# A change to a kernel

A Trainium2 kernel in raw Bass for eight cores. Each change is traced through the code before it is run; then its result is given, and at the end why.

## The inputs

The reference program's inputs, by name, type and shape, before any split over the cores:

~~~text
x: float32 [16, 128, 256]
ctx_512: float32 [16, 128, 64]
L0_xattn_Wc: float32 [256, 256]
L0_xattn_bc: float32 [256]
L0_ffn_gate_w: float32 [8, 256]
L0_ffn_w1: float32 [8, 256, 176]
L0_ffn_w3: float32 [8, 256, 176]
L0_ffn_w2: float32 [8, 176, 256]
L0_ffn_sw1: float32 [256, 352]
L0_ffn_sw3: float32 [256, 352]
L0_ffn_sw2: float32 [352, 256]
L1_ffn_router_w: float32 [256, 32]
L1_ffn_router_bias: float32 [32]
L1_ffn_w_gate: float32 [32, 256, 128]
L1_ffn_w_up: float32 [32, 256, 128]
L1_ffn_w_down: float32 [32, 128, 256]
L1_ffn_sw_gate: float32 [256, 256]
L1_ffn_sw_up: float32 [256, 256]
L1_ffn_sw_down: float32 [256, 256]
L2_xattn_Wq: float32 [256, 256]
L2_xattn_Wkv_expand: float32 [512, 64]
L2_xattn_Wout: float32 [256, 256]
L2_ffn_w_gate_up: float32 [2048, 256]
L2_ffn_w_proj: float32 [256, 1024]
L3_ffn_gate_w: float32 [8, 256]
L3_ffn_gate_bias: float32 [8]
L3_ffn_shared_gw: float32 [704, 256]
L3_ffn_shared_dw: float32 [256, 352]
L3_ffn_up_w: float32 [8, 352, 256]
L3_ffn_down_w: float32 [8, 256, 176]
~~~

## The kernel

This version passes the check below. Parts that the changes do not touch are left out, as marked.

~~~python
from collections import namedtuple
from contextlib import ExitStack
import numpy as np
import concourse.bass as bass
from concourse import mybir
from concourse.alu_op_type import AluOpType as ALU
F32 = mybir.dt.float32
F32R = mybir.dt.float32r
BF16 = mybir.dt.bfloat16
ACT = mybir.ActivationFunctionType
AX = mybir.AxisListType.X
CORES = 8
P = 128
NT = 2
T = NT * P
D = 256
KD = D // P
CD = 64
UNITS = 2 * NT
# ... lines 20 to 23 left out
ROUTED_SCALE = 2.5
BANK = 512
class Attention:
    def __init__(self, name, index, d, ng, own_kv, src, to_x, stats, keys, step):
        self.name, self.index, self.d, self.ng, self.slot = name, index, d, ng, P // ng
        self.own_kv = own_kv
        self.src, self.to_x = src, to_x
        self.stats = stats
        self.keys = keys
        self.rows = 3 * d
# ... lines 34 to 36 left out
        self.unit, self.step = UNITS * index, step
ATT = {
# ... lines 39 to 43 left out
def order(ng):
    res = [("T", 0, 0), ("K", 3, 0), ("F", 0, 0), ("F", 0, 1), ("T", 1, 0), ("K", 1, 0)]
# ... lines 46 to 60 left out
def with_others(stages, others, start, every=1):
    res = []
# ... lines 63 to 66 left out
def with_quant(stages, chunks, start):
# ... lines 68 to 70 left out
    at = [start + round(j * (len(stages) - 1 - start) / n) for j in range(n)]
    res = []
# ... lines 73 to 79 left out
N_GU = KD * 2 * 8 * P
# ... lines 81 to 92 left out
EI = 176
SHARED = 2 * EI
HIDDEN = SHARED + 8 * EI
NB8 = -(-HIDDEN // P)
HPAD = NB8 * P
NB32 = 34
NBQ = 8
W_UP, W_DOWN, W_C = KD * P, 2 * KD * P, 2 * KD * P + D
class Experts:
    def __init__(self, blocks, step, w, stats, route):
        self.n, self.step, self.w, self.stats, self.route = blocks, step, w, stats, route
F0 = Experts(NB8, 0, 0, 1, 0)
F1 = Experts(NB32, NB8, NB8, 3, 1)
F2 = Experts(NBQ, NB8 + NB32, None, 5, None)
F3 = Experts(NB8, NB8 + NB32 + NBQ, NB8 + NB32, 7, 2)
FFN = {"F0": F0, "F1": F1, "F2": F2, "F3": F3}
NW = 2 * NB8 + NB32
IDLE_START, IDLE_KEYS, IDLE_ATT = 9, 3, 18
IDLE_TURN = {"F0": 13, "F1": 6, "wq": 13, "F2": 13, "F3": 6}
# ... lines 112 to 118 stand in the diff
LW_C = sum(LIN_N[k] * LIN_K[k] for k in LIN_N)
TURNS = ["wc", "F0", "F1", "wq", "wout", "F2", "F3"]
TURN_LN = {"F0": 1, "F1": 3, "wq": 4, "F2": 5, "F3": 7}
PRODUCTS = ["wc", "F0", "F1", "wq", "wout", "F3"]
ROUTER = {"F0": "gate0", "F1": "router1", "F3": "gate3"}
FIRST_TILE_EARLY = ("F1", "F3")
KEYS1_AT = 3
KEYS2_AT = 4
KEYS2_UNITS = range(KEYS2_AT + 4, KEYS2_AT + 4 + 3 * UNITS, 3)
SEMAPHORES = (
# ... lines 129 to 138 stand in the diff
QUANT_AT = {F0: (range(KEYS1_AT, KEYS1_AT + 2 * TQ_F0, 2), 0),
            F1: (range(KEYS2_UNITS[-1] + 3, KEYS2_UNITS[-1] + 3 + 4 * TQ_F1, 4), TQ_F0 + TQ_A1)}
QUANT_STEPS = (("Qa", 0), ("Qg", 2), ("Qs", 2), ("Qw", 3), ("Qk", 3), ("Qd", 4), ("Qo", 5))
def ge(eng, semaphore, value):
    if value > 0:
        eng.wait_ge(semaphore, value)
def build(nc, x, ctx, lw, bias_c, bias_r, bias_g, wb, qw, out):
    stack = ExitStack()
    with stack:
        def sb(name, shape, dt=F32, where=stack):
            return where.enter_context(nc.sbuf_tensor(name, shape, dt))
        X = sb("X", [P, NT, D])
# ... lines 151 to 153 left out
        XT = sb("XT", [P, 2, KD, T], F32R)
# ... lines 155 to 158 left out
        IDENT = sb("IDENT", [P, P])
# ... lines 160 to 167 left out
        BG = sb("BG", [P, 8])
        ST6 = sb("ST6", [P, NT, 6])
        MV = sb("MV", [P, NT, 2])
        VE = sb("VE", [P, NT])
# ... lines 172 to 178 stand in the diff
        RI = sb("RI", [P, NT])
        RD = sb("RD", [P, 2, 16])
        ON = sb("ON", [P, 2, P])
        QX = sb("QX", [P, UNITS, BANK], F32R)
        KS1 = {"A1": sb("KS1_A1", [P, UNITS, 4 * P], F32R)}
        VU = {"A1": sb("VU_A1", [P, UNITS, 4, 36])}
        WQ = sb("WQ", [P, N_GU + NBQ * D], F32R)
# ... lines 186 to 190 left out
            KS1["A0"] = sb("KS1_A0", [P, UNITS, 2 * P], F32R, first_keys)
            VU["A0"] = sb("VU_A0", [P, UNITS, 2, 34], F32, first_keys)
        KS2 = sb("KS2", [P, UNITS, 4, 2, P], F32R)
        VU["A2"] = sb("VU_A2", [P, UNITS, 8, 34])
        with ExitStack() as att_stack:
            QXT1 = sb("QXT1", [P, 2, BANK], F32R, att_stack)
            QXT2 = sb("QXT2", [P, 2, BANK], F32R, att_stack)
# ... lines 198 to 212 stand in the diff
        def step_of(idx):
            return idx if idx < F3.w else idx + NBQ
        def turn_at(name):
            return NT * TURNS.index(name)
        def turn_bank(name, t):
            return B[(6 if name in FFN else 0) + t]
        def xn_at(name):
            return NT * list(TURN_LN).index(name)
        def mm_at(name):
            return sum(1 if p in FFN else NT for p in PRODUCTS[:PRODUCTS.index(name)])
# ... lines 223 to 229 stand in the diff
            return S.wlo, idx + 1 - sum(1 for i in LOW_BY_DVE if i < idx)
        def tokens(t):
            return bass.ts(t, P)
        def slots(view, a):
# ... lines 234 to 239 left out
        def quant_stages(f, i):
            if f not in QUANT_AT:
                return []
            steps, first = QUANT_AT[f]
# ... lines 244 to 248 left out
        def _(sp):
            sp.dma_start(X[:, 0], x[0]).then_inc(S.ld_x0, 16)
            sp.dma_start(CTX[:], ctx.rearrange("b p d -> p b d")).then_inc(S.ld_c, 16)
            sp.dma_start(X[:, 1], x[1]).then_inc(S.ld_x1, 16)
            def weights(idx):
                if idx >= RAW:
                    sp.wait_ge(*low_done(idx - RAW))
                sp.dma_start(WS[:, idx % RAW], wb[idx]).then_inc(WSEM[idx % RAW], 16)
            def quant_load(c):
                ge(sp, S.q_w, c - 1)
                sp.dma_start(QA[:, c % 2], qw[:, bass.ts(c, TQ_C)]).then_inc((S.ld_q0, S.ld_q1)[c % 2], 16)
            for idx in range(RAW):
                weights(idx)
            sp.dma_start(LWRAW[:], lw).then_inc(S.ld_lw, 16)
            for dst, src in ((BC, bias_c), (BR, bias_r), (BG, bias_g)):
                n = src.shape[0]
                sp.dma_start(dst[:], src.rearrange("(a n) -> a n", a=1).to_broadcast([P, n])).then_inc(S.ld_b, 16)
            for idx in range(RAW, NW):
                weights(idx)
                if idx == FIRST_SPLIT - 1:
                    sp.wait_ge(S.lwl, 1)
                    quant_load(0)
                    quant_load(1)
                for c in range(2, N_TQ):
# ... lines 273 to 277 left out
                    elif before < BEFORE_A2:
                        after = F1.w + QUANT_AT[F1][0][before - TQ_F0 - TQ_A1] + 3 + AHEAD + RAW
                    else:
                        after = F1.w + F1.n - 1 + AHEAD + RAW
# ... lines 282 to 288 stand in the diff
        @block.gpsimd
        def _(pool):
            made = [0]
            def const(ins):
                ins.then_inc(S.const, 1)
                made[0] += 1
                pool.wait_ge(S.const, made[0])
            def identity():
                const(nc.gpsimd.memset(IDENT[:], 0.0))
                nc.gpsimd.affine_select(out=IDENT[:], in_=IDENT[:], compare_op=ALU.not_equal, fill=1.0, base=0,
                                        pattern=[[-1, P]], channel_multiplier=1).then_inc(S.ident, 1)
                const(nc.gpsimd.memset(HALF[:], -0.5))
            def causal_masks():
                for n, (held, of_query, of_key) in enumerate(((KK, 1, -1), (AO, -1, 1))):
# ... lines 303 to 305 left out
                    nc.gpsimd.affine_select(out=view, in_=view, compare_op=ALU.is_ge, fill=NEG, base=0,
                                            pattern=[[0, 4], [of_key, P]], channel_multiplier=of_query).then_inc(S.mask, 1)
# ... lines 308 to 322 left out
            def own_values_zero():
                a = ATT["A2"]
                pool.wait_ge(S.o, UNITS)
# ... lines 326 to 331 left out
            def own_keys(n):
                a, b, u, k = ATT["A2"], n // 2, n % 2, n % 2
                src, dst = heads(KK[:, b, bass.ts(u, P)], a), slots(KU[:, k], a)
                if n == 0:
                    pool.wait_ge(S.kt, 2)
                    pool.wait_ge(S.kv_mm, NT)
                    nc.gpsimd.memset(KU[:].bitcast(F32), -1.0).then_inc(S.pad, 1)
                    pool.wait_ge(S.pad, 4)
                pool.wait_ge(S.kv_out, b + 1)
                ge(pool, S.ku_t, n - 1)
                nc.gpsimd.tensor_copy(dst[:, :, :, 0:a.d], src)
                nc.gpsimd.tensor_copy(dst[:, :, :, a.d:2 * a.d], src).then_inc(S.ku_hi, 1)
                pool.wait_ge(S.ku_hi, n + 1)
                nc.gpsimd.tensor_tensor(dst[:, :, :, 2 * a.d:3 * a.d], src, dst[:, :, :, 0:a.d].bitcast(F32),
                                        ALU.subtract).then_inc(S.ku, 1)
            def query_pads(a):
                ge(pool, S.rq, a.unit)
                for n in range(UNITS):
                    last = nc.gpsimd.memset(slots(QX[:, n], a)[:, :, :, a.rows:].bitcast(F32), 0.0)
                last.then_inc(S.qpad, 1)
            def split_low(idx):
# ... lines 353 to 362 stand in the diff
                    pool.wait_ge(S.q_k, c + 1)
                    pool.wait_ge(S.q_w, c + 1)
                    nc.gpsimd.tensor_tensor(QS[:, k], QK[:, k], QW[:, k], ALU.subtract).then_inc(S.q_d, 1)
                    pool.wait_ge(S.q_d, c + 1)
                    nc.gpsimd.tensor_tensor(QK[:, k], QW[:, k], QS[:, k], ALU.add).then_inc(S.q_r, 1)
            def group_ones():
                nc.gpsimd.memset(GROUP[:], 0.0).then_inc(S.group, 1)
                for g in range(P // TQ_G):
# ... lines 371 to 380 stand in the diff
                            own_keys(KEYS2_UNITS.index(i))
            identity()
            query_pads(ATT["A0"])
            zero_keys("A0")
# ... lines 385 to 391 left out
            nc.gpsimd.tensor_tensor(LW[:, 1], LWRAW[:], LW[:, 0].bitcast(F32), ALU.subtract).then_inc(S.lwl, 1)
            pool.wait_ge(S.ld_b, 3 * 16)
            pool.wait_ge(S.qh, UNITS)
            for t in range(NT):
                nc.gpsimd.tensor_tensor(X[:, t], X[:, t], BC[:], ALU.add).then_inc(S.wcb, 1)
# ... lines 397 to 409 stand in the diff
                quant(stage, c)
                if (stage, c) == ("O", 1):
                    root(3, 0)
            root(3, 1)
            experts(F1)
            query_pads(ATT["A2"])
            for t in range(NT):
                root(4, t)
            for stage, c, _ in ORDER["A2"]:
# ... lines 419 to 424 stand in the diff
            query_pads(ATT["A3"])
            for t in range(NT):
# ... lines 427 to 433 stand in the diff
            def split_high(idx):
                act.wait_ge(WSEM[idx % RAW], 16 * (idx // RAW + 1))
                if idx >= RING:
                    act.wait_ge(S.dn, step_of(idx - RING) + 1)
                nc.scalar.copy(WH[:, idx % RING], WS[:, idx % RAW]).then_inc(S.whi, 1)
# ... lines 439 to 447 left out
            def first_silu():
                act.wait_ge(S.ones, 1)
                nc.scalar.activation(ONE_SILU[:], ONES[:], ACT.Silu)
            def high(name):
                for t in range(NT):
                    act.wait_ge(S.ln_t, turn_at(name) + t + 1)
                    nc.scalar.copy(XT[:, 0, :, tokens(t)], turn_bank(name, t)[:, 0:D].rearrange("p (c q) -> p c q", c=KD)).then_inc(S.ln_hi, 1)
            def query_high(a, xbase, n):
                b, u = n // 2, n % 2
                if n == 0:
                    act.wait_ge(S.qpad, a.index + 1)
# ... lines 459 to 461 left out
                else:
                    act.wait_ge(S.ln_out, out_at("wq") + b + 1)
                    src = AO[:, b, bass.ts(u, P)]
                nc.scalar.copy(slots(QX[:, n], a)[:, :, :, 2 * a.d:3 * a.d], heads(src, a)).then_inc(S.qhi, 1)
# ... lines 466 to 479 left out
            def attention(a, xbase=None):
# ... lines 481 to 483 left out
                for stage, n, s in ORDER[a.name]:
# ... lines 485 to 512 left out
                    if stage == "M":
                        act.wait_ge(S.mask, 2)
                        nc.scalar.copy((MQ, MK)[n][:], (KK, AO)[n][:].rearrange("p t d -> p (t d)")).then_inc(S.mask, 1)
            def exponentials(f):
                if f is F0:
                    act.wait_ge(S.re, 1)
                    nc.scalar.activation(R8[1][:], R8[0][:], ACT.Exp).then_inc(S.ep, 1)
                else:
                    act.wait_ge(S.ln_out, out_at("F1" if f is F1 else "F3") + 1)
                    n = 32 if f is F1 else 8
                    nc.scalar.activation((RT if f is F1 else R8)[0][:], LG[:, :, 0:n], ACT.Exp).then_inc(S.ep, 1)
            def own_keys(at):
                if at == 0:
                    act.wait_ge(S.kv_t, 1)
                    nc.scalar.copy(XTC[:, 0], B[6][0:CD, 0:T]).then_inc(S.kv_hi, 1)
                if at == 3:
                    a = ATT["A2"]
                    act.wait_ge(S.vu, 3)
                    for t in range(NT):
                        act.wait_ge(S.kv_mm, t + 1)
                        of_v = B[6 + t][:, D:].rearrange("p (u g j d) -> p u g j d", u=2, g=a.ng, j=4)
                        for u in range(2):
                            for g in range(a.ng):
                                c = g * (a.d + 1)
                                nc.scalar.copy(VU["A2"][:, 2 * t + u, 4 * g:4 * g + 4, c:c + a.d], of_v[:, u, g])
                        nc.scalar.copy(KK[:, t], B[6 + t][:, 0:D]).then_inc(S.kv_out, 1)
                if at + KEYS2_AT - 4 in KEYS2_UNITS:
                    n = KEYS2_UNITS.index(at + KEYS2_AT - 4)
                    act.wait_ge(S.ku_t, n + 1)
                    act.wait_ge(S.pad, 3)
                    a = ATT["A2"]
                    for g in range(a.ng):
                        row = slice(g * a.slot, (g + 1) * a.slot)
                        last = nc.scalar.copy(KS2[row, n, :, g], B[6 + n % 2][row].rearrange("p (j k) -> p j k", j=4))
                    last.then_inc(S.k2own, 1)
            def experts(f):
                def silu(i):
                    n = f.step + i
                    act.wait_ge(S.gate, n + 1)
                    ge(act, S.mul, n - 2)
# ... lines 553 to 573 stand in the diff
                    for stage, c in quant_stages(f, i):
# ... lines 575 to 582 stand in the diff
            high("wc")
# ... lines 584 to 594 stand in the diff
            high("F2")
            experts(F2)
            attention(ATT["A3"], 2 * UNITS)
            high("F3")
# ... lines 599 to 601 left out
        def _(dve):
            linked = [0]
            def link(ins):
                ins.then_inc(S.chain, 1)
                linked[0] += 1
                dve.wait_ge(S.chain, linked[0])
            def stats(k, t):
                n = NT * k + t
                nc.vector.bn_stats(ST6[:, t], X[:, t]).then_inc(S.bn, 1)
                dve.wait_ge(S.bn, n + 1)
                nc.vector.bn_aggr(MV[:, t], ST6[:, t]).then_inc(S.ag, 1)
                dve.wait_ge(S.ag, n + 1)
                nc.vector.tensor_scalar(VE[:, t:t + 1], MV[:, t, 1:2], LN_EPS, None, ALU.add).then_inc(S.ve, 1)
            def normalise(k, t, cols, signal):
                dve.wait_ge(S.rs, NT * k + t + 1)
                nc.vector.tensor_scalar(XN[:, t, cols], X[:, t, cols], MV[:, t, 0:1], RS[:, t:t + 1],
                                        ALU.subtract, ALU.mult).then_inc(signal, 1)
            def keys(name):
# ... lines 620 to 627 left out
                nc.vector.tensor_tensor(kx[:, :, 2 * a.d:3 * a.d], of_ctx, kx[:, :, 0:a.d].bitcast(F32),
                                        ALU.subtract).then_inc(S.kx, 1)
            def turn(name):
# ... lines 631 to 633 left out
                for t in range(NT):
# ... lines 635 to 637 left out
                    hi = XT[:, 0, :, tokens(t)]
                    nc.vector.tensor_tensor(XT[:, 1, :, tokens(t)], turn_bank(name, t)[:, 0:D].rearrange("p (c q) -> p c q", c=KD),
                                            hi.bitcast(F32), ALU.subtract).then_inc(S.ln_lo, 1)
            def product(name, stats_of=None):
                for t in range(NT):
                    dve.wait_ge(S.ln_mm, mm_at(name) + t + 1)
                    got = B[2 + t][:, 0:D]
# ... lines 645 to 652 left out
            def logits(f):
# ... lines 654 to 657 left out
                got = B[5][:, 0:NT * n].rearrange("p (t n) -> p t n", t=NT)
                nc.vector.tensor_scalar(LG[:, :, 0:n], got, 1.0 if f is F0 else -1.0, None, ALU.mult).then_inc(S.ln_out, 1)
                if f is F0:
                    dve.wait_ge(S.ln_out, out_at(name) + 1)
# ... lines 662 to 680 left out
            def route_of_8(f, part):
                r0, r1, r5 = R8[0][:], R8[1][:], R8[5][:]
                soft = f is F0
                if part == 0:
                    logits(f)
                    if soft:
                        of_all = LG[:, :, 0:8]
                        link(nc.vector.tensor_reduce(R1[:], of_all, AX, ALU.max))
                        nc.vector.tensor_tensor(r0, of_all, R1[:].unsqueeze(2).to_broadcast([P, NT, 8]),
                                                ALU.subtract).then_inc(S.re, 1)
                if part == 1:
                    dve.wait_ge(S.ep, f.route + 1)
                    if soft:
                        total = share(r1, 8)
                        link(nc.vector.tensor_tensor(r0, r1, total, ALU.mult))
                    else:
                        inverse_of_one_more(r0)
                        link(nc.vector.tensor_tensor(r1, r0, BG[:].unsqueeze(1).to_broadcast([P, NT, 8]), ALU.add))
                    largest(r0 if soft else r1, 2)
                if part == 2:
# ... lines 701 to 718 stand in the diff
                four = biased.rearrange("p t (g i) -> p t g i", i=4)
                if part == 0:
                    logits(f)
                if part == 1:
                    dve.wait_ge(S.ep, f.route + 1)
# ... lines 724 to 742 left out
                    link(nc.vector.tensor_scalar(masked, masked, 0.0, None, ALU.add))
                    largest(masked, 8)
                    mark(masked, biased, masked)
                if part == 5:
# ... lines 747 to 753 stand in the diff
                if a.src == "x":
                    normalise(a.stats, b, cols, S.axn)
                    src = heads(XN[:, b, cols], a)
                    nc.vector.tensor_scalar(qx[:, :, :, 0:a.d], heads(X[:, b, cols], a), MV[:, b, 0:1], RS[:, b:b + 1],
                                            ALU.subtract, ALU.mult).then_inc(S.qh, 1)
                else:
                    src = heads(AO[:, b, cols], a)
                    dve.wait_ge(S.ln_out, out_at("wq") + b + 1)
                    nc.vector.tensor_copy(qx[:, :, :, 0:a.d], src).then_inc(S.qh, 1)
                dve.wait_ge(S.qh, a.unit + n + 1)
                nc.vector.tensor_tensor(qx[:, :, :, a.d:2 * a.d], src, qx[:, :, :, 0:a.d].bitcast(F32),
                                        ALU.subtract).then_inc(S.qlo, 1)
            def quant(stage, c, bank):
                k = c % 2
                if stage == "Qs":
                    dve.wait_ge(S.q_sum, c + 1)
                    ge(dve, S.q_r, c - 1)
                    nc.vector.tensor_scalar(QS[:, k], bank[:], 1.0 / TQ_G, 1e-8, ALU.mult, ALU.max).then_inc(S.q_s, 1)
                if stage == "Qk":
# ... lines 773 to 778 left out
                    nc.vector.tensor_tensor(QK[:, k], QK[:, k], QG[:, k], ALU.mult).then_inc(S.q_k, 1)
                if stage == "Qd":
                    dve.wait_ge(S.q_k, c + 1)
                    dve.wait_ge(S.q_w, c + 1)
                    nc.vector.tensor_tensor(QS[:, k], QK[:, k], QW[:, k], ALU.subtract).then_inc(S.q_d, 1)
                    dve.wait_ge(S.q_d, c + 1)
                    nc.vector.tensor_tensor(QK[:, k], QW[:, k], QS[:, k], ALU.add).then_inc(S.q_r, 1)
            def attention(a, to_stats=None):
                dve.wait_ge(S.qpad, a.index + 1)
# ... lines 788 to 790 left out
                for stage, n, s in ORDER[a.name]:
# ... lines 792 to 801 left out
                    if stage == "O":
                        b, cols = n // 2, bass.ts(n % 2, P)
                        if a.to_x and n == 2:
                            dve.wait_ge(S.qhi, a.unit + 2)
# ... lines 806 to 808 left out
                        got = bank[:, 0:4 * a.m].rearrange("p (j g c) -> p j g c", j=4, g=a.ng)
                        rd = RD[:, n % 2, 0:4 * a.ng].rearrange("p (j g) -> p j g", j=4)
                        nc.vector.reciprocal(rd, got[:, :, :, a.d]).then_inc(S.rd, 1)
                        dve.wait_ge(S.rd, u0 + 1)
                        dst = ON[:, n % 2] if a.to_x else AO[:, b, cols]
                        done = nc.vector.tensor_tensor(heads(dst, a), got[:, :, :, 0:a.d],
                                                       rd.unsqueeze(3).to_broadcast([P, 4, a.ng, a.d]), ALU.mult)
                        if a.to_x:
                            done.then_inc(S.on, 1)
                            dve.wait_ge(S.on, on + n + 1)
                            done = nc.vector.tensor_tensor(X[:, b, cols], X[:, b, cols], ON[:, n % 2], ALU.add)
                        done.then_inc(S.o, 1)
# ... lines 821 to 825 left out
                    if stage == "W":
                        dve.wait_ge(S.whi, n + 1)
                        nc.vector.tensor_tensor(WL[:, n % RING], WS[:, n % RAW], WH[:, n % RING].bitcast(F32),
                                                ALU.subtract).then_inc(S.wlo_dve, 1)
            def own_keys():
# ... lines 831 to 898 stand in the diff
                    for t in range(NT):
# ... lines 900 to 912 stand in the diff
                        stats(to_stats, t)
            nc.vector.memset(XT[:, 0].bitcast(F32), 1.0)
            nc.vector.memset(ONES[:], 1.0).then_inc(S.ones, 1)
            for t in range(NT):
# ... lines 917 to 933 left out
            turn("F2")
            experts(F2, 6)
            attention(ATT["A3"], 7)
            turn("F3")
# ... lines 938 to 947 stand in the diff
            def keys(name, bank):
                j = key_index(name)
                pe.wait_ge(S.kx, j + 1)
                for n in range(UNITS):
                    last = nc.tensor.transpose(bank[:, tokens(n)], KX[:, tokens(n)].bitcast(F32), IDENT[:])
                last.then_inc(S.kt, 1)
            def turn(name):
                for t in range(NT):
# ... lines 956 to 960 left out
                    else:
                        a = ATT["A0" if name == "wc" else "A2"]
                        pe.wait_ge(S.o, a.unit + 2 * t + 2)
# ... lines 964 to 969 left out
            def router(name):
                n, at = LIN_N[ROUTER[name]], LIN_AT[ROUTER[name]]
                for t in range(NT):
                    res = B[5][:, bass.ts(t, n)]
                    for part in range(2):
                        pe.wait_ge((S.ln_hi, S.ln_lo)[part], turn_at(name) + t + 1)
# ... lines 976 to 982 left out
            def product(name):
                pe.wait_ge(S.lwl, 1)
                n = LIN_N[name]
                for t in range(NT):
                    pe.wait_ge(S.ln_lo, turn_at(name) + t + 1)
                    res = B[2 + t][:, 0:n]
# ... lines 989 to 997 left out
            def attention(a):
                def turned(stage, n):
# ... lines 1000 to 1044 left out
                for stage, n, s in ORDER[a.name]:
# ... lines 1046 to 1065 left out
                    elif stage == "O":
                        bank = turned("O", n)
                        pe.wait_ge(S.ot, a.unit + n + 1)
# ... lines 1069 to 1071 left out
            def own_keys(at):
                if at == 0:
                    for t in range(NT):
                        last = nc.tensor.transpose(B[6][0:CD, tokens(t)], CTX[:, t], IDENT[:])
                    last.then_inc(S.kv_t, 1)
                if at == 2:
                    pe.wait_ge(S.kv_lo, 1)
                    w = bass.ds(LIN_AT["wkv"], LIN_N["wkv"])
                    for t in range(NT):
                        three(B[6 + t][:], XTC[:, 0, tokens(t)], XTC[:, 1, tokens(t)], LW[0:CD, 0, w],
                              LW[0:CD, 1, w]).then_inc(S.kv_mm, 1)
                if at + KEYS2_AT - 3 in KEYS2_UNITS:
                    n = KEYS2_UNITS.index(at + KEYS2_AT - 3)
                    pe.wait_ge(S.ku, n + 1)
                    pe.wait_ge(S.kv_out, NT)
                    ge(pe, S.k2own, n - 1)
                    for j in range(4):
                        last = nc.tensor.transpose(B[6 + n % 2][:, tokens(j)], KU[:, n % 2, tokens(j)].bitcast(F32), IDENT[:])
                    last.then_inc(S.ku_t, 1)
            def experts(name):
                f = FFN[name]
                def gate_up(i):
                    n = f.step + i
                    if f is F2:
                        pe.wait_ge(S.q_out, N_TQ)
# ... lines 1097 to 1106 stand in the diff
                            for c in range(KD):
                                x, first, final = XT[:, part, c], part == 0 and c == 0, part == 1 and c == KD - 1
                                if f is F2:
                                    w = WQ[:, bass.ts((2 * c + side) * NBQ + i, P)]
                                    last = nc.tensor.matmul(bank[:, 0:T], w, x, start=first, stop=final)
                                    continue
                                at = bass.ds(side * W_UP + c * P, P)
                                last = nc.tensor.matmul(bank[:, 0:T], WH[:, k, at], x, start=first, stop=final)
# ... lines 1115 to 1133 stand in the diff
                            res, w = B[6 + t][:, 0:D], WQ[:, bass.ds(N_GU + i * D, D)]
                            nc.tensor.matmul(res, hi, w, start=i == 0, stop=False)
                            last = nc.tensor.matmul(res, lo, w, start=False, stop=i == f.n - 1)
# ... lines 1137 to 1146 stand in the diff
                    for t in range(NT):
                        last = nc.tensor.matmul(B[4 + t][:, 0:2], SQ[:, i % 2, tokens(t)], ONES[:], start=i == 0, stop=i == f.n - 1)
                    last.then_inc(S.ss, 1)
                if f is F2:
                    keep_clock(2, B[1], IDENTR[:], KS1["A1"][:, 0])
# ... lines 1152 to 1163 stand in the diff
                        if stage == "Qs":
                            if f is F0:
                                pe.wait_ge(S.k2, 2)
                            else:
                                pe.wait_ge(S.k2own, UNITS)
# ... lines 1169 to 1172 left out
            pe.wait_ge(S.ones, 1)
# ... lines 1174 to 1201 left out
def _blocks(gate, up, down):
    n = -(-gate.shape[1] // P)
    res = np.zeros((n, P, W_C), np.float32)
# ... lines 1205 to 1208 left out
    for at, w in ((0, gate), (W_UP, up)):
# ... lines 1210 to 1215 left out
def layout(i):
# ... lines 1217 to 1227 left out
    w0 = _blocks(cat([i["L0_ffn_sw1"], _wide(i["L0_ffn_w1"])], 1), cat([i["L0_ffn_sw3"], _wide(i["L0_ffn_w3"])], 1),
                 cat([i["L0_ffn_sw2"], i["L0_ffn_w2"].reshape(-1, D)]))
    w1 = _blocks(cat([i["L1_ffn_sw_gate"], _wide(i["L1_ffn_w_gate"])], 1), cat([i["L1_ffn_sw_up"], _wide(i["L1_ffn_w_up"])], 1),
                 cat([i["L1_ffn_sw_down"], i["L1_ffn_w_down"].reshape(-1, D)]))
    e3, s3 = i["L3_ffn_up_w"].transpose(0, 2, 1), i["L3_ffn_shared_gw"].T
    w3 = _blocks(cat([s3[:, SHARED:], _wide(e3[:, :, 0:EI])], 1), cat([s3[:, 0:SHARED], _wide(e3[:, :, EI:])], 1),
# ... lines 1234 to 1250 left out
~~~

## The check

Each version is built for the chip and then run in the instruction-level simulator with its race detector on. The run must end, and the outputs must be finite and agree with the reference within bounds. A version can fail by a data race, a semaphore race, a deadlock, NaN or inf, wrong values, a read of memory that it has not written, or a refusal by the build. The simulator fills memory that was never written with NaN and refuses most reads of bytes that still belong to an earlier tile.

## Change 1, to the kernel above

~~~diff
--- before.py
+++ after.py
@@ -112,7 +112,10 @@
 RAW, RING = 4, 8
 LAG = 3
 AHEAD = RING - LAG - 1
+HALF_E = 32
+TURN_AT = 3
 FIRST_SPLIT = 6
+EARLY = 4
 LIN_N = {"gate0": 8, "wc": 256, "router1": 32, "wq": 256, "wkv": 512, "wout": 256, "gate3": 8}
 LIN_K = {k: 1 if k == "wkv" else KD for k in LIN_N}
 LIN_AT = {k: sum(LIN_N[j] * LIN_K[j] for j in list(LIN_N)[:i]) for i, k in enumerate(LIN_N)}
@@ -129,10 +132,10 @@
     "ld_x0 ld_x1 ld_c ld_b ld_lw st_out0 st_out1 const ident mask pad lwh lwl chain "
     "bn ag ve rs ep "
     "ln_xn ln_t ln_hi ln_lo ln_mm ln_out wcb "
-    "re wgt wgx wgx_shared "
+    "re wgt wts wtt wtk sel sw "
     "kx kt k2 vu kv_t kv_hi kv_lo kv_mm kv_out ku_hi ku ku_t k2own "
     "axn qh qhi qlo tq q1 f mx rq q2 st ex pv ot tb rd on o qpad "
-    "w0 w1 w2 w3 whi wlo wlo_dve gate gu sil mul av wb ah al dn y ones sq ss ms rms acc "
+    "w0 w1 w2 w3 whi wlo wlo_dve gate gu sil mul wb ah al dn ones sq ss ms rms acc "
     "ld_q0 ld_q1 group q_w q_g q_a q_sum q_s q_k q_d q_r q_out"
 ).split()
 Semaphores = namedtuple("Semaphores", SEMAPHORES)
@@ -172,7 +175,10 @@
         RS = sb("RS", [P, NT])
         HALF = sb("HALF", [P, NT])
         LG = sb("LG", [P, NT, 32])
-        WGT = sb("WGT", [P, NT, 32])
+        WTS = sb("WTS", [P, NT, 2 * HALF_E], F32R)
+        WT = sb("WT", [2 * HALF_E, T], F32R)
+        SEL8 = sb("SEL8", [2 * HALF_E, HPAD], F32R)
+        SEL32 = sb("SEL32", [2 * HALF_E, HALF_E], F32R)
         RT = [sb(f"RT{i}", [P, NT, 32]) for i in range(3)]
         R8 = [sb(f"R8_{i}", [P, NT, 8]) for i in range(6)]
         R1 = sb("R1", [P, NT])
@@ -198,15 +204,14 @@
             EX = sb("EX", [P, 4, BANK], F32, att_stack)
             OT = sb("OT", [P, 2, BANK], F32, att_stack)
         SIL = sb("SIL", [P, 3, T])
-        AV = sb("AV", [P, 3, T])
         AH = sb("AH", [P, 3, T], F32R)
         AL = sb("AL", [P, 3, T], F32R)
-        WGX = sb("WGX", [P, NT, HPAD])
+        SQ = sb("SQ", [P, 2, T])
+        sb("UNUSED", [P, 10 * BANK - 11 * T])
         with ExitStack() as lw_stack:
             LWRAW = sb("LWRAW", [P, LW_C], F32, lw_stack)
         QA = sb("QA", [P, 2, TQ_C])
         QW, QG, QU, QS, QK = (sb(f"Q{n}", [P, 2, TQ_C], BF16) for n in "WGUSK")
-        SQ = sb("SQ", [P, 2, T])
         B = [stack.enter_context(nc.psum_tensor(f"B{i}", [P, BANK], F32)) for i in range(8)]
         S = Semaphores(*(stack.enter_context(nc.semaphore(n)) for n in SEMAPHORES))
         WSEM = (S.w0, S.w1, S.w2, S.w3)
@@ -223,7 +228,13 @@
         def out_at(name):
             return mm_at(name)
         def routed_at(f, i):
-            return max(0, i - 2) + (NB8 - 2 if f is F3 else 0)
+            return max(0, i - 2) + {F0: 0, F1: NB8 - 2, F2: 0, F3: NB8 + NB32 - 4}[f]
+        def routed(f):
+            return f in (F0, F1, F3)
+        def down_bank(f, t):
+            return B[5][:, bass.ts(t, D)] if f is F1 else B[6 + t][:, 0:D]
+        def hidden(n):
+            return B[2 + n % 2][:, T:2 * T]
         def low_done(idx):
             if idx in LOW_BY_DVE:
                 return S.wlo_dve, LOW_BY_DVE.index(idx) + 1
@@ -282,7 +293,7 @@
                     if idx == after:
                         quant_load(c)
             for t in range(NT):
-                sp.wait_ge(S.acc, 2 * NT + t + 1)
+                sp.wait_ge(S.acc, 3 * NT + t + 1)
                 sp.dma_start(out[t], X[:, t]).then_inc((S.st_out0, S.st_out1)[t], 16)
             sp.wait_ge(S.st_out0, 16)
             sp.wait_ge(S.st_out1, 16)
@@ -353,10 +364,22 @@
                 pool.wait_ge(S.whi, idx + 1)
                 nc.gpsimd.tensor_tensor(WL[:, idx % RING], WS[:, idx % RAW], WH[:, idx % RING].bitcast(F32),
                                         ALU.subtract).then_inc(S.wlo, 1)
-            def weight_columns_shared(attention):
-                pool.wait_ge(S.o, attention.unit + UNITS)
-                nc.gpsimd.memset(WGX[:, :, 2 * P:SHARED], 1.0)
-                nc.gpsimd.memset(WGX[:, :, HIDDEN:], 1.0).then_inc(S.wgx_shared, 1)
+            def whose_hidden():
+                for half in range(2):
+                    rows = slice(half * HALF_E, (half + 1) * HALF_E)
+                    const(nc.gpsimd.memset(SEL8[rows].bitcast(F32), 1.0))
+                    const(nc.gpsimd.affine_select(out=SEL8[rows], in_=SEL8[rows].bitcast(F32), compare_op=ALU.is_ge, fill=0.0, base=0,
+                                                  pattern=[[1, HPAD]], channel_multiplier=-EI))
+                    nc.gpsimd.affine_select(out=SEL8[rows], in_=SEL8[rows].bitcast(F32), compare_op=ALU.is_ge, fill=0.0, base=EI - 1,
+                                            pattern=[[-1, HPAD]], channel_multiplier=EI).then_inc(S.sel, 1)
+                    const(nc.gpsimd.memset(SEL32[rows].bitcast(F32), 0.0))
+                    nc.gpsimd.affine_select(out=SEL32[rows], in_=SEL32[rows].bitcast(F32), compare_op=ALU.not_equal, fill=1.0, base=0,
+                                            pattern=[[-1, HALF_E]], channel_multiplier=1).then_inc(S.sel, 1)
+                    pool.wait_ge(S.sel, 2 * half + 2)
+            def shared_weights(turned):
+                ge(pool, S.wtt, turned)
+                const(nc.gpsimd.memset(WTS[:].bitcast(F32), 0.0))
+                nc.gpsimd.memset(WTS[:, :, 0:2].bitcast(F32), 1.0).then_inc(S.wts, 1)
             def quant(stage, c):
                 if stage == "Qk":
                     k = c % 2
@@ -371,10 +394,13 @@
                     pool.wait_ge(S.group, g + 1)
                     nc.gpsimd.memset(GROUP[bass.ts(g, TQ_G), bass.ts(g, TQ_G)], 1.0).then_inc(S.group, 1)
                 pool.wait_ge(S.group, 1 + P // TQ_G)
+            def early(f):
+                for i in range(EARLY):
+                    split_low(f.w + AHEAD + i)
             def experts(f):
                 for i in range(f.n):
                     ahead = f.w + i + AHEAD
-                    if FIRST_SPLIT <= ahead < NW:
+                    if FIRST_SPLIT <= ahead < NW and not (f is not F0 and i < EARLY):
                         split_low(ahead)
                     if f is F1:
                         if i in KEYS2_UNITS:
@@ -397,13 +423,15 @@
             zero_keys("A1")
             values("A1")
             group_ones()
-            weight_columns_shared(ATT["A0"])
+            shared_weights(0)
+            whose_hidden()
             for t in range(NT):
                 root(1, t)
             experts(F0)
             query_pads(ATT["A1"])
             for t in range(NT):
                 root(2, t)
+            early(F1)
             causal_masks()
             own_values_zero()
             for stage, c, _ in ORDER["A1"]:
@@ -419,6 +447,8 @@
                 quant(stage, c)
             for t in range(NT):
                 root(5, t)
+            early(F3)
+            shared_weights(2)
             for t in range(NT):
                 pool.wait_ge(S.ms, t + 1)
                 nc.gpsimd.tensor_tensor(RI[:, t:t + 1], R1[:, t:t + 1], HALF[:, t:t + 1], ALU.pow).then_inc(S.rms, 1)
@@ -427,7 +457,6 @@
                 root(6, t)
             for t in range(NT):
                 root(7, t)
-            weight_columns_shared(ATT["A3"])
             experts(F3)
         @block.scalar
         def _(act):
@@ -553,21 +582,22 @@
                     nc.scalar.activation(SIL[:, n % 3], B[n % 2][:, 0:T], ACT.Silu).then_inc(S.sil, 1)
                 def hidden_high(i):
                     n = f.step + i
-                    if f in (F0, F3) and i >= 2:
-                        act.wait_ge(S.av, routed_at(f, i) + 1)
-                    else:
-                        act.wait_ge(S.mul, n + 1)
+                    act.wait_ge(S.mul, n + 1)
                     if f is F2:
                         ge(act, S.ss, i - 1)
-                        nc.scalar.activation(SQ[:, i % 2], AV[:, n % 3], ACT.Square).then_inc(S.sq, 1)
+                        nc.scalar.activation(SQ[:, i % 2], hidden(n), ACT.Square).then_inc(S.sq, 1)
                     ge(act, S.dn, n - 2)
-                    nc.scalar.copy(AH[:, n % 3], AV[:, n % 3]).then_inc(S.ah, 1)
-                parted = 2 if f in (F0, F3) else 1
+                    nc.scalar.copy(AH[:, n % 3], hidden(n)).then_inc(S.ah, 1)
+                def token_weights():
+                    act.wait_ge(S.wtt, f.route + 1)
+                    nc.scalar.copy(WT[:], B[4][0:2 * HALF_E, 0:T]).then_inc(S.wtk, 1)
                 for i in range(f.n):
                     silu(i)
-                    if i >= parted:
-                        hidden_high(i - parted)
-                    if f is not F2 and FIRST_SPLIT <= f.w + i + AHEAD < NW:
+                    if routed(f) and i == TURN_AT:
+                        token_weights()
+                    if i >= 1:
+                        hidden_high(i - 1)
+                    if routed(f) and FIRST_SPLIT <= f.w + i + AHEAD < NW and not (f is not F0 and i < EARLY):
                         split_high(f.w + i + AHEAD)
                     if f is F0 and i == KEYS1_AT:
                         keys("A1", B[5])
@@ -575,8 +605,10 @@
                         quant(stage, c)
                     if f is F1:
                         own_keys(i - KEYS2_AT)
-                for i in range(f.n - parted, f.n):
-                    hidden_high(i)
+                hidden_high(f.n - 1)
+            def early(f):
+                for i in range(EARLY):
+                    split_high(f.w + AHEAD + i)
             act.wait_ge(S.ident, 1)
             nc.scalar.copy(IDENTR[:], IDENT[:]).then_inc(S.ident, 1)
             attention(ATT["A0"], 0)
@@ -584,11 +616,13 @@
             high("F0")
             exponentials(F0)
             experts(F0)
+            early(F1)
             attention(ATT["A1"], UNITS)
             high("F1")
             exponentials(F1)
             experts(F1)
             high("wq")
+            early(F3)
             attention(ATT["A2"])
             first_silu()
             high("wout")
@@ -701,18 +735,13 @@
                     mark(r5, r5, r0 if soft else r1)
                     link(nc.vector.tensor_tensor(r1, r1 if soft else r0, r5, ALU.mult))
                     total = share(r1, 8)
-                    nc.vector.tensor_tensor(WGT[:, :, 0:8], r1, total, ALU.mult).then_inc(S.wgt, 1)
-                if 2 <= part < 6:
-                    weight_columns(f, part - 2)
-            def weight_columns(f, pair):
-                if pair == 0:
-                    dve.wait_ge(S.wgt, f.route + 1)
-                    dve.wait_ge(S.wgx_shared, 1 if f is F0 else 2)
-                cols = bass.ds(SHARED + 2 * pair * EI, 2 * EI)
-                for t in range(NT):
-                    last = nc.vector.tensor_copy(WGX[:, t, cols].rearrange("p (e i) -> p e i", i=EI),
-                                                 WGT[:, t, 2 * pair:2 * pair + 2].unsqueeze(2).to_broadcast([P, 2, EI]))
-                last.then_inc(S.wgx, 1)
+                    link(nc.vector.tensor_tensor(r1, r1, total, ALU.mult))
+                    dve.wait_ge(S.wts, 1 if soft else 2)
+                    weights_in_two(r1, 2, 8)
+            def weights_in_two(v, at, n):
+                high, low = WTS[:, :, at:at + n], WTS[:, :, HALF_E + at:HALF_E + at + n]
+                link(nc.vector.tensor_copy(high, v))
+                nc.vector.tensor_tensor(low, v, high.bitcast(F32), ALU.subtract).then_inc(S.wgt, 1)
             def route_of_32(f, part):
                 r0, r1, r2, r3, r4, r5 = (r[:] for r in R8)
                 chances, biased, masked = (r[:] for r in RT)
@@ -747,7 +776,9 @@
                     link(nc.vector.tensor_tensor(chances, chances, masked, ALU.mult))
                     total = share(chances, 32)
                     link(nc.vector.tensor_tensor(chances, chances, total, ALU.mult))
-                    nc.vector.tensor_scalar(WGT[:], chances, ROUTED_SCALE, None, ALU.mult).then_inc(S.wgt, 1)
+                    link(nc.vector.tensor_scalar(chances, chances, ROUTED_SCALE, None, ALU.mult))
+                    dve.wait_ge(S.wtt, 1)
+                    weights_in_two(chances, 0, 32)
             def queries(a, n):
                 b, cols = n // 2, bass.ts(n % 2, P)
                 qx = slots(QX[:, n], a)
@@ -831,68 +862,51 @@
                 dve.wait_ge(S.kv_hi, 1)
                 nc.vector.tensor_tensor(XTC[:, 1], B[6][0:CD, 0:T], XTC[:, 0].bitcast(F32), ALU.subtract).then_inc(S.kv_lo, 1)
             def experts(f, to_stats=None):
+                def weigh(i):
+                    n = f.step + i
+                    dve.wait_ge(S.sil, n + 1)
+                    dve.wait_ge(S.wb, routed_at(f, i) + 1)
+                    nc.vector.tensor_tensor(SIL[:, n % 3], B[4][:, 0:T], SIL[:, n % 3], ALU.mult).then_inc(S.sw, 1)
                 def mul(i):
                     n = f.step + i
+                    if routed(f) and i >= 2:
+                        weigh(i)
+                        dve.wait_ge(S.sw, routed_at(f, i) + 1)
+                    else:
+                        dve.wait_ge(S.sil, n + 1)
                     dve.wait_ge(S.gu, n + 1)
-                    dve.wait_ge(S.sil, n + 1)
-                    ge(dve, S.al, n - 2)
-                    nc.vector.tensor_tensor(AV[:, n % 3], B[2 + n % 2][:, 0:T], SIL[:, n % 3], ALU.mult).then_inc(S.mul, 1)
-                def weigh(i):
-                    n = f.step + i
-                    dve.wait_ge(S.mul, n + 1)
-                    dve.wait_ge(S.wb, routed_at(f, i) + 1)
-                    nc.vector.tensor_tensor(AV[:, n % 3], B[4][:, 0:T], AV[:, n % 3], ALU.mult).then_inc(S.av, 1)
+                    ge(dve, S.al, n - 1)
+                    nc.vector.tensor_tensor(hidden(n), B[2 + n % 2][:, 0:T], SIL[:, n % 3], ALU.mult).then_inc(S.mul, 1)
                 def low(i):
                     n = f.step + i
                     dve.wait_ge(S.ah, n + 1)
                     ge(dve, S.dn, n - 2)
-                    nc.vector.tensor_tensor(AL[:, n % 3], AV[:, n % 3], AH[:, n % 3].bitcast(F32), ALU.subtract).then_inc(S.al, 1)
-                def add(i):
-                    n = f.step + i
-                    dve.wait_ge(S.dn, n + 1)
-                    ge(dve, S.y, i)
-                    for t in range(NT):
-                        got = B[4 + n % 2][:, bass.ts(t, D)]
-                        if i < 2:
-                            last = nc.vector.tensor_tensor(X[:, t], got, X[:, t], ALU.add)
-                        else:
-                            last = nc.vector.scalar_tensor_tensor(out=X[:, t], in0=got, scalar=WGT[:, t, i - 2:i - 1],
-                                                                  in1=X[:, t], op0=ALU.mult, op1=ALU.add)
-                    last.then_inc(S.y, 1)
+                    nc.vector.tensor_tensor(AL[:, n % 3], hidden(n), AH[:, n % 3].bitcast(F32), ALU.subtract).then_inc(S.al, 1)
                 def route(part):
                     if f is F1:
                         route_of_32(f, part)
                     elif f is not F2:
                         route_of_8(f, part)
-                parted = 2 if f in (F0, F3) else 1
                 route(0)
                 for i in range(f.n):
                     mul(i)
-                    if i >= parted:
-                        low(i - parted)
-                    route(i + 1)
-                    if f in (F0, F3) and i >= 3:
-                        weigh(i - 1)
-                    if f is F1:
-                        if i >= LAG:
-                            add(i - LAG)
-                        if i == KEYS2_AT:
-                            own_keys()
+                    if i == 0:
+                        route(1)
+                        if f is F1:
+                            route(2)
+                    elif not (routed(f) and i == 2):
+                        low(i - 1)
+                    if i == 1 and routed(f):
+                        for part in range(3, 6) if f is F1 else (2,):
+                            route(part)
+                        low(1)
+                    if f is F1 and i == KEYS2_AT:
+                        own_keys()
                     if f is F0 and i == KEYS1_AT - 1:
                         keys("A1")
                     for stage, c in quant_stages(f, i):
                         quant(stage, c, B[5 if f is F0 else 6])
-                if f in (F0, F3):
-                    weigh(f.n - 1)
-                for i in range(f.n - parted, f.n):
-                    low(i)
-                if f is F1:
-                    for i in range(f.n - LAG, f.n):
-                        add(i)
-                    dve.wait_ge(S.y, f.n)
-                    for t in range(NT):
-                        stats(to_stats, t)
-                    return
+                low(f.n - 1)
                 dve.wait_ge(S.dn, f.step + f.n)
                 if f is F2:
                     dve.wait_ge(S.ss, f.n)
@@ -900,13 +914,13 @@
                         nc.vector.tensor_scalar(R1[:, t:t + 1], B[4 + t][:, 0:1], 1.0 / (f.n * P), RMS_EPS,
                                                 ALU.mult, ALU.add).then_inc(S.ms, 1)
                 for t in range(NT):
-                    at = NT * (F0, F2, F3).index(f) + t
+                    at = NT * (F0, F1, F2, F3).index(f) + t
                     if f is F2:
                         dve.wait_ge(S.rms, t + 1)
                         done = nc.vector.scalar_tensor_tensor(out=X[:, t], in0=B[6 + t][:, 0:D], scalar=RI[:, t:t + 1],
                                                               in1=X[:, t], op0=ALU.mult, op1=ALU.add)
                     else:
-                        done = nc.vector.tensor_tensor(X[:, t], B[6 + t][:, 0:D], X[:, t], ALU.add)
+                        done = nc.vector.tensor_tensor(X[:, t], down_bank(f, t), X[:, t], ALU.add)
                     done.then_inc(S.acc, 1)
                     if to_stats:
                         dve.wait_ge(S.acc, at + 1)
@@ -938,10 +952,10 @@
             experts(F3)
         @block.tensor
         def _(pe):
-            def three(res, l_hi, l_lo, r_hi, r_lo, first=True, last=True):
-                nc.tensor.matmul(res, l_hi, r_hi, start=first, stop=False)
-                nc.tensor.matmul(res, l_hi, r_lo, start=False, stop=False)
-                return nc.tensor.matmul(res, l_lo, r_hi, start=False, stop=last)
+            def three(res, l_hi, l_lo, r_hi, r_lo, first=True, last=True, halves=False):
+                nc.tensor.matmul(res, l_hi, r_hi, start=first, stop=False, skip_group_check=halves)
+                nc.tensor.matmul(res, l_hi, r_lo, start=False, stop=False, skip_group_check=halves)
+                return nc.tensor.matmul(res, l_lo, r_hi, start=False, stop=last, skip_group_check=halves)
             def keep_clock(n, bank, by, of):
                 for _ in range(n):
                     nc.tensor.matmul(bank[:, 0:of.shape[1]], by, of, start=True, stop=True)
@@ -1097,10 +1111,14 @@
                     else:
                         pe.wait_ge(*low_done(f.w + i))
                         k = (f.w + i) % RING
-                    ge(pe, S.mul, n - 1)
+                    ge(pe, S.sil, n - 1)
                     if i == 0 and f is not F2:
                         router(name)
                     for bank, side, signal in ((B[n % 2], 0, S.gate), (B[2 + n % 2], 1, S.gu)):
+                        if side == 1 and routed(f) and i > TURN_AT:
+                            weights_to_hidden(i if i > TURN_AT + 1 else TURN_AT)
+                        if side == 1:
+                            ge(pe, S.al, n - 1)
                         for part in range(2):
                             if i == 0 and side == 0:
                                 pe.wait_ge((S.ln_hi, S.ln_lo)[part], turn_at(name) + NT)
@@ -1115,19 +1133,23 @@
                                 if part == 0:
                                     nc.tensor.matmul(bank[:, 0:T], WL[:, k, at], x, start=False, stop=False)
                         last.then_inc(signal, 1)
+                def weights_turned():
+                    pe.wait_ge(S.wgt, f.route + 1)
+                    for t in range(NT):
+                        last = nc.tensor.transpose(B[4][0:2 * HALF_E, tokens(t)], WTS[:, t].bitcast(F32), IDENT[:])
+                    last.then_inc(S.wtt, 1)
                 def weights_to_hidden(i):
-                    n = f.step + i
-                    pairs = min(4, -(-((i + 1) * P - SHARED) // (2 * EI)))
-                    pe.wait_ge(S.wgx, (0 if f is F0 else 4) + pairs)
-                    ge(pe, S.av, routed_at(f, i))
-                    for t in range(NT):
-                        last = nc.tensor.transpose(B[4][:, tokens(t)], WGX[:, t, bass.ts(i, P)], IDENT[:])
-                    last.then_inc(S.wb, 1)
+                    if i == 2:
+                        pe.wait_ge(S.wtk, f.route + 1)
+                        pe.wait_ge(S.sel, 4)
+                    ge(pe, S.sw, routed_at(f, i))
+                    whose = SEL32[:, i - 2:i - 1].to_broadcast([2 * HALF_E, P]) if f is F1 else SEL8[:, bass.ts(i, P)]
+                    nc.tensor.matmul(B[4][:, 0:T], whose, WT[:], start=True, stop=True).then_inc(S.wb, 1)
                 def down(i):
                     n = f.step + i
                     pe.wait_ge(S.al, n + 1)
-                    if f is F1:
-                        ge(pe, S.y, i - 1)
+                    if f is F1 and i == 0:
+                        pe.wait_ge(S.ln_out, out_at("F1") + 1)
                     for t in range(NT):
                         hi, lo = AH[:, n % 3, tokens(t)], AL[:, n % 3, tokens(t)]
                         if f is F2:
@@ -1137,10 +1159,7 @@
                             continue
                         k = (f.w + i) % RING
                         w_hi, w_lo = WH[:, k, W_DOWN:], WL[:, k, W_DOWN:]
-                        if f is F1:
-                            last = three(B[4 + n % 2][:, bass.ts(t, D)], hi, lo, w_hi, w_lo)
-                        else:
-                            last = three(B[6 + t][:, 0:D], hi, lo, w_hi, w_lo, i == 0, i == f.n - 1)
+                        last = three(down_bank(f, t), hi, lo, w_hi, w_lo, i == 0 and (f is not F1 or t == 0), i == f.n - 1, f is F1)
                     last.then_inc(S.dn, 1)
                 def squares(i):
                     pe.wait_ge(S.sq, i + 1)
@@ -1152,12 +1171,16 @@
                 for i in range(f.n + LAG):
                     if i < f.n:
                         gate_up(i)
-                    if f in (F0, F3) and 2 <= i - 1 < f.n:
-                        weights_to_hidden(i - 1)
-                    if i >= LAG:
-                        if f is F2:
-                            squares(i - LAG)
+                    if routed(f) and i == TURN_AT + 1:
+                        weights_to_hidden(i)
+                    if f is F2 and i >= LAG:
+                        squares(i - LAG)
+                    if i >= LAG and not (routed(f) and i == TURN_AT + 1):
                         down(i - LAG)
+                    if routed(f) and i == TURN_AT:
+                        down(i + 1 - LAG)
+                        weights_turned()
+                        weights_to_hidden(2)
                     if f is F0 and i == KEYS1_AT:
                         keys("A1", B[5])
                     for stage, c in quant_stages(f, i):
~~~

### Trace

**Step 1. Hunks in order.**
- Constants: HALF_E=32, TURN_AT=3, EARLY=4.
- Semaphores: wts, wtt, wtk, sel, sw come; wgx, wgx_shared, av, y go.
- SBUF: WTS, WT, SEL8, SEL32 replace WGT; AV and WGX go; SQ moves; UNUSED pads.
- Helpers: `routed_at`, `routed`, `down_bank` (F1 to B[5]), `hidden` (upper half of B[2], B[3]).
- SP: the acc target becomes 3*NT+t+1.
- Pool: `whose_hidden`, `shared_weights`, `early`, skipped splits.
- ACT: `token_weights`, `hidden_high` from PSUM, `early`.
- DVE: weights in two parts, `weigh` on SIL in place, new low order, F1 sum from PSUM.
- PE: al and sil waits, `weights_turned`, a selecting matmul into B[4], down order.

**Step 2. Space and aliases.** The att_stack buffers shown are QXT1, QXT2, EX, OT: 2+2+4+2 = 10 banks. The new run is SIL, AH, AL, SQ = 11T, plus `10 * BANK - 11 * T`, which is exactly 10 BANK. LWRAW, loaded during A0, therefore begins past the attention buffers. SQ now overlies EX. F2 writes SQ after A2, and A3's scores follow PE's squares in PE order. New tensors cost 512+1024+7168+128 B; WGT, AV and WGX, less the UNUSED pad, give back about as much. The full total cannot be formed.

**Step 3. Is the hidden bank overwritten early?** `hidden(n)` is columns 256:512 of B[2+n%2], written by `mul(n)`. Its readers are ACT's copy (and F2's Square before it), then `low(n)`, which waits ah n+1. PE's up product n+2 writes the same bank after `ge(pe, S.al, n - 1)`, which there is n+1, so `low(n)` has ended. During ACT's read DVE can be in `mul(n+1)`, in the other bank. The Trainium skill's PSUM page makes any two engines in one bank and quadrant collide; these waits keep them apart. `mul` has one PSUM input and a 4-byte output, so it is legal. The up product's start clears bits, not data. The gate bank only needs silu(n-2): `ge(pe, S.sil, n - 1)`.

**Step 4. Deadlock at F0's start?**
- PE trips 0 to 2: the up product of 2 needs al 1, `low(0)`, on DVE at trip 1.
- DVE trip 1: mul(1), low(0), route(2), low(1). `low(1)` needs ah 2: ACT trip 2, after silu(2), whose gate product waits for `low_done` and sil 1.
- PE trip 3: the up product needs al 2; then down(0), down(1), transposes on wgt 1, and the matmul for block 2 on wtk 1. ACT's `token_weights` follows silu(3), whose gate precedes the transposes.
- DVE trip 2: `weigh(2)` needs wb 1, now coming. `keys("A1")` follows, and PE's keys come after that matmul.
- PE trip 4: `weights_to_hidden(3)` needs sw 1, then al 3. `low(2)` comes after mul(3), whose wb 2 was issued before the al wait. Then block 4 needs sw 2.

No cycle appears in these trips.

**Step 5. Middle and last trips.** At trip 5 block 5 needs sw 3, from weigh(4), whose wb was issued at trip 4; al 4 is low(3), on DVE trip 4; down(2) follows. At trip 13 block 13 is selected; trips 14 to 16 give down 11, 12, 13. Each block goes down once: 0 and 1 at trip 3, none at 4, then i-3. AH and AL slots wait dn n-2: hidden_high(5) needs dn 3, down(2), at PE trip 5, while ACT reaches it after silu(6).

**Step 6. Counts over phases.** Routed blocks: F0 12, F1 32, so F1 starts at 12 = NB8-2 and F3 at 14+34-4 = 44. wtt, wtk and wgt rise once each for F0, F1, F3, matching `f.route + 1` for routes 0, 1, 2. acc is 2 per phase; F3 gives 7 and 8, as SP waits.

**Step 7. WTS, WT and B[4].** Pool zeroes WTS, waits through `const`, sets columns 0 and 1 to one, and raises wts. F0 writes 2:10 and 34:42. F1 waits wtt 1 and writes all 64 columns. `shared_weights(2)` waits wtt 2, and F3 waits wts 2. All 64 rows of WT are thus finite. WT's next write follows a later wtt, raised after PE's older matmuls in program order. B[4] is rewritten only after wtk or sw.

**Step 8. Values.** SEL8 row p is one where 176p <= h <= 176p+175, so rows 0 and 1 are shared and 2 to 9 the experts; columns from 1760 take row 10, a zero weight on padding. Rows 32 to 63 repeat this for the low parts, with a slice starting at partition 32; how `affine_select` counts rows there the Trainium skill does not say. Counting from the slice gives the wanted matrix, while counting from the tensor would lose only the low parts. SEL32 column i-2 serves F1's block i, broadcast with step 0 over 128 columns. Scaling silu commutes with the up product.

**Step 9. F1's two sums in B[5].** Start stands only at i == 0 and t == 0. The PSUM page says one first matmul clears the whole bank over its quadrants, so t = 1 overwrites on clear bits and then adds. Columns are disjoint, and the router's logits are read before, by `pe.wait_ge(S.ln_out, out_at("F1") + 1)`. F1's quant uses B[6], own_keys B[6] and B[7]. `skip_group_check` answers the group test.

**Step 10. Early splits.** F0 splits to 17, early(F1) takes 18 to 21, and F1 resumes at 22. dn for 10 to 13 is reached on PE after F0. Loads 18 to 21 need low 14 to 17, already split. early(F3) takes 52 to 55, needing low 48 to 51, F1's last four. The last two A2 chunks load after 55, so they do not hold these. The rule placing A1's chunks is left out; a chunk placed before load 21 and freed only in A1 would block ACT, but nothing printed shows that.

**Step 11. Removed waits.** y, av and wgx vanish with their increments in the printed lines. X is now written once per F1 tile after dn, and `stats` follows the acc wait.

**Step 12. Weighing.** No fault was found. The riskiest access is the PSUM half that holds the hidden values beside the up product, closed by `ge(pe, S.al, n - 1)`. Left over are the partition-32 selection, the step-0 stationary operand and unseen lines. The forecast is a pass.

Verdict before the run: it passes the check (chance of passing: 77 in 100).

### Result

The version passed the check.

## Why change 1 passed

A near version failed with a data race:

~~~text
PsumBankConflict: PSUM bank conflict (core 0): Activation READ(B2) and the earlier PE WRITE(B2) both use PSUM bank 2, partitions 0-31, and nothing orders them: the earlier instruction is PE instruction #184 and engine Activation is only synchronized with PE instructions through #166.
Prior Instruction I-3277 :  PE Matmult out=[dt.float32@B2_set:[[512, 128], [1, 256]]] in=[dt.float32r@XT_set+768:[[1024, 128], [1, 256]], dt.float32r@WH_set+1920:[[6144, 128], [1, 128]]] start_tensor_calc=False stop_tensor_calc=True tile_size=(128, 128) tile_position=(0, 0)  update:S[gu]++1
[cut]
~~~

From that version to this one (the hunks that bear on the fault; 4 others are left out):

~~~diff
--- before.py
+++ after.py
@@ -895,13 +895,10 @@
                         if f is F1:
                             route(2)
-                    else:
+                    elif not (routed(f) and i == 2):
                         low(i - 1)
-                    if i == 1:
-                        if f is F1:
-                            route(3)
-                            route(4)
-                            route(5)
-                        else:
-                            route(2)
+                    if i == 1 and routed(f):
+                        for part in range(3, 6) if f is F1 else (2,):
+                            route(part)
+                        low(1)
                     if f is F1 and i == KEYS2_AT:
                         own_keys()
@@ -1115,8 +1112,12 @@
                         pe.wait_ge(*low_done(f.w + i))
                         k = (f.w + i) % RING
-                    ge(pe, S.mul, n - 1)
+                    ge(pe, S.sil, n - 1)
                     if i == 0 and f is not F2:
                         router(name)
                     for bank, side, signal in ((B[n % 2], 0, S.gate), (B[2 + n % 2], 1, S.gu)):
+                        if side == 1 and routed(f) and i > TURN_AT:
+                            weights_to_hidden(i if i > TURN_AT + 1 else TURN_AT)
+                        if side == 1:
+                            ge(pe, S.al, n - 1)
                         for part in range(2):
                             if i == 0 and side == 0:
~~~

The place most easily broken is the upper half of `B[2 + n % 2]`. DVE puts the hidden values there, ACT's `hidden_high` and DVE's `low` read them, and PE's up product two blocks later writes the same bank. `ge(pe, S.al, n - 1)`, placed before that product, keeps it right. For n = 2 it asks al 1, raised by `low(0)`, which itself waits for ah 1, so both readers have ended. The rule is the PSUM skill page's: two engines may not use one bank and quadrant together, even at disjoint columns.

The near version had only `ge(pe, S.mul, n - 1)`. That is met as soon as `mul(0)` has written the hidden values, just when ACT starts reading. The message's PE write has `update:S[gu]++1`, and `WH_set+1920` = 2*768 + 384 is ring slot 2, up side, second K half. The Activation read is likely `hidden_high(0)` against block 2's up product; the message as printed does not name the ACT instruction.

The new wait needs `low(1)` early. PE's trip 3 up product asks al 2, while `mul(2)` waits for a wb that PE issues only later in that trip. Calling `low(1)` in trip 1 and skipping it at `i == 2` prevents that deadlock (that variant: not run).

On a chip. No chip run of this version is shown, and a pass in the simulator leaves that open.

The trace in hindsight. Step 3 decided it: it picked the bank that the near version broke and closed it with the al wait, with n+1 counted correctly for product n+2. Step 4 rightly followed `low(1)` in its new place, though it did not say that leaving it at trip 2 would deadlock.

One step is false. Step 7 says "B[4] is rewritten only after wtk or sw". The transposes of `weights_turned` write B[4] after `pe.wait_ge(S.wgt, f.route + 1)`, and F2's `squares` write it after sq. The conclusion stands for the routed phases: wgt comes later on DVE than the preceding phase's `weigh` reads.

Step 8 left open how `affine_select` counts a slice from partition 32; the pass agrees with counting from the slice, but does not prove it, since nothing printed shows that the bounds would catch the lost low parts. Steps 2 and 10 rested on left-out lines for total space and A1's chunks; the pass settles both for the build and simulator.

To carry over. When an intermediate moves from SBUF into the spare half of a matmul's PSUM bank, make the next matmul into that bank wait for the last reader of the intermediate, not its writer, and then check that this reader's place in its queue does not wait on a later PE instruction.
